# A change to a kernel

A Trainium2 kernel in raw Bass. Each change is traced through the code before it is run; then its result is given, and at the end why.

## The inputs

From the reference program:

~~~python
kernel_name = 'mk_gnn_preln_d4_gnn_r32_5d1252'
~~~

The reference program's inputs, by name, type and shape:

~~~text
x: float32 [3125, 128]
src: int32 [103125]
dst: int32 [103125]
edge_attr_16: float32 [103125, 16]
edge_type_8: int32 [103125]
L0_gnn_W: float32 [128, 256]
L0_gnn_b: float32 [256]
L2_gnn_W_rel: float32 [8, 128, 128]
L2_gnn_W_self_w: float32 [128, 128]
L2_gnn_W_self_b: float32 [128]
L3_gnn_W_lin: float32 [128, 128]
L3_gnn_W_edge: float32 [128, 16]
L3_gnn_att_src: float32 [1, 4, 32]
L3_gnn_att_dst: float32 [1, 4, 32]
L3_gnn_att_edge: float32 [1, 4, 32]
L3_gnn_bias: float32 [128]
L3_gnn_ln_gamma: float32 [128]
L3_gnn_ln_beta: float32 [128]
~~~

## The kernel

This version passes the check below. Parts that the changes do not touch are left out, as marked.

~~~python
import concourse.bass as bass
from concourse import mybir
from contextlib import ExitStack
FP = mybir.dt.float32
BF = mybir.dt.bfloat16
F16 = mybir.dt.float16
U8 = mybir.dt.uint8
I32 = mybir.dt.int32
ALU = mybir.AluOpType
ACT = mybir.ActivationFunctionType
AX = mybir.AxisListType
PE = mybir.EngineType.PE
DVE = mybir.EngineType.DVE
P = 128
N = 3125
D = 128
E = 103125
H, C = 4, 32
ED = 16
R = 8
NB = 26
NPAD = NB * P
K = 26
IT = 31
T = K * IT
HK = K // 2
NQ = 7
RG = 4 * K
G = 8
GL = T - (G - 1) * RG
TAIL = E - (T - 1) * P
PAD_NODE = 25 * P - 1
ARENA = 6 * NPAD + 3 * K * ED + 3 * T * H
BIG = 1.0e37
EPS = 1e-5
W_ALL = 16 * 13
OF = {"gcn": 0, "rel": NB, "att": 2 * NB, "end": 3 * NB}
FULL = N // P
REST = N - FULL * P
NP = K // 2
W = 14
HI = 25
BW = HI * P
SLAB = (12 * P, 13 * P)
def mm(n):
    return n * T
class Ring:
    def __init__(self, name, sem, share):
        self.oh = sem(name + "_onehot_ready")
        self.mm = sem(name + "_tile_added")
        self.ix = sem(name + "_index_chunk_copied")
        self.share = share
        self.g = [sem(f"{name}_gathered{k}") for k in range(K // share)]
    def wait_gathered(self, eng, k, m, i):
        if k % self.share == 0:
            eng.wait_ge(self.g[k // self.share], 16 * self.share * (m * IT + i + 1))
def build(nc, x, src, dst, ea, et, w0, b0, wrel, wself, bself, wlin, wedge, attsrc, attdst, attedge,
          bias, gamma, beta, out):
    ctx = ExitStack()
    with ctx:
        def sb(name, shape, dt=FP):
            return ctx.enter_context(nc.sbuf_tensor(name, shape, dt))
        def sem(name):
            return ctx.enter_context(nc.semaphore(name))
        def dram(name, shape, dt=FP):
            return nc.dram_tensor(name, shape, dt, kind="Internal").ap()
        tab = [dram(f"tab{n}", (NPAD, D)) for n in (0, 1)]
        tab2 = dram("tab2", (NPAD * R, D))
        tab3 = dram("tab3", (NPAD, D))
        tabs = [tab[0], tab[1], tab2, tab3]
        block_lin = dram("block_lin", (T, 2), I32)
        src_lo_row = dram("src_lo_row", (T * P,), BF)
        dst_lo_row = dram("dst_lo_row", (T * P,), BF)
        ends = dram("ends", (5, H, T))
        carries = dram("carries", (2, H, T))
        X = sb("X", [P, NB, D])
        Hn = sb("Hn", [P, NB, D])
        arena = sb("arena", [P, ARENA])
        at = 0
        def carve(n):
            nonlocal at
            at += n
            assert at <= ARENA
            return arena[:, at - n:at]
        agg = carve(NPAD).rearrange("p (b d) -> p b d", d=D)
        cen = carve(NPAD).rearrange("p (b d) -> p b d", d=D)
        oh = carve(K * 256).rearrange("p (k w) -> p k w", w=256)
        xg = carve(K * D).rearrange("p (k d) -> p k d", d=D)
        xw = carve(K * D).rearrange("p (k d) -> p k d", d=D)
        ea_buf = carve(2 * K * ED).rearrange("p (s k f) -> p s k f", s=2, f=ED)
        ea_tmp = carve(K * ED).rearrange("p (k f) -> p k f", f=ED)
        EA = carve(T * H).rearrange("p (i h k) -> p i h k", h=H, k=K)
        SDZM = carve(2 * T * H)
        count = arena[:, ARENA - HI * BW // 4:ARENA].bitcast(U8).rearrange("p (b d) -> p b d", d=BW)
        parts = arena[:, NPAD:NPAD + 3 * NPAD // 2].bitcast(BF).rearrange("p (n d) -> p n d", n=3)
        left = arena[:, NPAD + 3 * NPAD // 2:3 * NPAD]
        slab_at = (0, SLAB[0] // 2)
        slabs = [left[:, slab_at[n]:slab_at[n] + SLAB[n] // 2].bitcast(BF) for n in range(2)]
        deg_row = arena[0:1, 0:BW]
        src_oh = arena[:, 2 * NPAD:2 * NPAD + K * P // 2].bitcast(BF).rearrange("p (k n) -> p k n", k=K)
        pair_at = (0, 2 * NPAD + K * P // 2)
        assert pair_at[1] + NP * HI * W // 2 + K <= ARENA - HI * BW // 4
        slo_buf = arena[:, pair_at[1] + NP * HI * W // 2:pair_at[1] + NP * HI * W // 2 + K]
        pair_oh = [arena[:, a:a + NP * HI * W // 2].bitcast(BF).rearrange("p (s n) -> p s n", s=NP) for a in pair_at]
        sq = oh.rearrange("p k w -> p (k w)")[:, 0:NPAD].rearrange("p (b d) -> p b d", d=D)
        t2_stage = xg.rearrange("p k d -> p (k d)")[:, 0:2 * R * D].rearrange("p (s n) -> p s n", s=2)
        at = 0
        SROW = IT * P
        zt = carve(SROW)
        brk = carve(SROW)
        dt_ = carve(SROW)
        fw = carve(SROW)
        bw = carve(SROW)
        ch = arena[0:H, 0:9 * T].rearrange("h (q t) -> h q t", t=T)
        at = NPAD
        rows = carve(4 * K * P // 2).bitcast(BF).rearrange("p (w s n) -> p w s n", w=2, s=2)
        ohs = carve(NQ * 2 * P).bitcast(BF).rearrange("p (s n) -> p s n", s=NQ)
        ohd = carve(NQ * 2 * P).bitcast(BF).rearrange("p (s n) -> p s n", s=NQ)
        hi_mask = carve(2 * K * NB).rearrange("p (s k b) -> p s k b", s=2, b=NB)
        prod = carve(2 * 4 * NB * H).rearrange("p (s n) -> p s n", s=2)
        sd_two = carve(2 * K * 2 * H).rearrange("p (s k w) -> p s k w", s=2, w=2 * H)
        at = NPAD * 2
        rows_i = [carve(G * P).bitcast(I32).rearrange("p (g e) -> p g e", e=P) for _ in range(3)]
        rows_f = [carve(G * P).rearrange("p (g e) -> p g e", e=P) for _ in range(5)]
        lo_i = carve(G * P).bitcast(I32).rearrange("p (g e) -> p g e", e=P)
        lo_b = [carve(G * P // 2).bitcast(BF).rearrange("p (g e) -> p g e", e=P) for _ in range(2)]
        rel = sb("rel", [P, T])
        hi = sb("hi", [P, T])
        idx = sb("idx", [P, T], I32)
        hidx = sb("hidx", [P, T], I32)
        idx_buf = sb("idx_buf", [P, K], I32)
        SD, ZM = (SDZM[:, n * T * H:(n + 1) * T * H].rearrange("p (i h k) -> p i h k", h=H, k=K) for n in range(2))
        code = sb("code", [P, T])
        slo = sb("slo", [P, T])
        base_row = sb("base_row", [1, T // 2], I32)
        base_f = arena[0:1, 2 * T:2 * T + T // 2]
# ... lines 137 to 148 left out
        part = sb("part", [P, 1])
        wide = sb("wide", [P, 256])
        wide_b = sb("wide_b", [P, 256], BF)
        ident = sb("ident", [P, P])
        ones = sb("ones", [P, P])
# ... lines 154 to 165 left out
        WR = sb("WR", [P, R, D])
        WSn = sb("WSn", [P, D])
        WS = sb("WS", [P, D])
        BS = sb("BS", [1, D])
        WLn = sb("WLn", [P, D])
        WL = sb("WL", [P, D + 2 * H])
        WE = sb("WE", [P, ED])
# ... lines 173 to 176 left out
        U = sb("U", [P, H, ED])
        vecs = sb("vecs", [P, 3, D])
        ssrc = sb("ssrc", [P, NB, H])
        sdst = sb("sdst", [P, NB + 1, H])
        den = sb("den", [P, NB, H])
# ... lines 182 to 194 left out
        ps = ctx.enter_context(nc.psum_tensor("ps", [P, 4096], FP))
        BK = 512
# ... lines 197 to 202 left out
        s_io = sem("iotas_written")
        s_v = sem("vector_steps")
        s_a = sem("scalar_steps")
        s_t = sem("index_turned")
        s_tc = sem("index_copied")
        s_scr = sem("index_scratch_written")
        s_b0 = sem("block_row_loaded")
        s_pe0 = sem("weights_turned")
        slow, main = Ring("slow", sem, HK), Ring("main", sem, 1)
        s_z = sem("psum_zeroed")
        s_acc_free = sem("psum_read")
        s_tabw = sem("table_written")
        s_tabr = sem("table_ready")
        s_ea = [sem(f"edge_attr_loaded{k}") for k in range(2)]
        s_eau = sem("edge_attr_used")
        s_xw = sem("rows_weighted")
        s_st = sem("block_staged")
        s_tp = sem("block_turned")
        s_lt = sem("turned_copied")
        s_mo = sem("block_multiplied")
        s_of = sem("block_taken")
        s_ae = sem("act_block_out")
        s_t2 = [sem(f"tab2_block_written{k}") for k in range(2)]
        s_row = [sem(f"lo_rows_loaded{k}") for k in range(2)]
        s_rowu = sem("lo_rows_used")
        s_qoh = sem("quad_onehots")
        s_qmm = sem("quad_picked")
        s_qd = sem("quad_reduced")
        s_pass_a = sem("pass_a_done")
        s_zs = sem("scores_staged")
        s_zt = sem("scores_turned")
        s_ztc = sem("scores_turned_copied")
        s_dt = sem("dst_rows_loaded")
        s_ends = sem("ends_moved")
        s_out = sem("out_written")
        s_et = sem("edge_term_steps")
        s_ae0 = sem("gelu_block")
        s_xb = sem("block_added")
        s_hm = sem("hi_mask_written")
        s_pr = sem("quad_steps")
        s_qd = sem("quad_psum_read")
        s_eb = sem("weights_staged")
        s_base = sem("pair_bases_loaded")
        s_bc = sem("pair_bases_spread")
        s_cnt0 = sem("counts_zeroed")
        s_po = sem("pair_onehots")
        s_so = sem("source_onehots")
        s_slo = sem("source_columns_copied")
        s_pm = sem("pair_multiplied")
        s_pa = sem("pair_added")
        s_sl = [sem(f"slab_ready{n}") for n in range(2)]
        s_su = [sem(f"slab_used{n}") for n in range(2)]
        s_tot = sem("degrees_turned")
        s_flag = sem("flag_written")
        s_sv = sem("vector_steps_slow")
        s_dense = sem("dense_sums_done")
        s_split = [sem(f"table_split{n}") for n in range(2)]
        s_tabs = sem("slow_table_ready")
        s_prod = sem("quad_masked")
        s_sdc = sem("two_blocks_read")
        s_rq = sem("reduced")
        s_ect = sem("ends_turned")
        s_held = sem("pool_waits_over")
        zmf = ZM[:, :, :, :].rearrange("p i h k -> p (i h k)")
        eaf = EA[:, :, :, :].rearrange("p i h k -> p (i h k)")
        ready = {m: sem("ready_" + m) for m in (
            "pads_set index_rows index_cols att weights c0 c0_var h0 ln0_sq ln0_std deg sqrt_deg table0 agg0 "
            "c1 c1_var ln1_sq ln1_std table1 c2 c2_var ln2_sq ln2_std h2 c3 c3_var ln3_sq ln3_std h3 table3 "
            "dst_pads ends_cols ends carries carries_read alpha exp c4 c4_var ln4_sq ln4_std elu_min elu_exp "
            "score_tables weights3 bases counted deg_row parts0 parts1 final").split()}
        block = ctx.enter_context(nc.Block())
        class Steps:
            def __init__(self, eng, s):
                self.eng, self.sem, self.n = eng, s, 0
            def __call__(self, ins):
                ins.then_inc(self.sem, 1)
                self.n += 1
                self.eng.wait_ge(self.sem, self.n)
        def take_flag(eng):
            eng.wait_ge(s_flag, 1)
            return eng.value_load(flag[0:1, 0:1], min_val=0, max_val=1)
        @block.sync
        def _(sp):
# ... lines 286 to 316 left out
            for g in range(G):
                n = RG if g < G - 1 else GL
                sp.dma_start(block_lin[g * RG:g * RG + n, :], b0_lin[0:n, g, :]).then_inc(s_scr, 16)
            for row, b in ((src_lo_row, lo_b[0]), (dst_lo_row, lo_b[1])):
# ... lines 321 to 328 left out
            def write_table(n, mark):
                sp.wait_ge(ready[mark], 1)
                sp.dma_start(tabs[n].rearrange("(b p) d -> p b d", p=P), agg[:, :, :]).then_inc(s_tabr, 16)
            def slow_table(n, mark):
                sp.wait_ge(ready[mark], 1)
                sp.dma_start(tabs[n].rearrange("(b p) d -> p b d", p=P), agg[:, :, :]).then_inc(s_tabs, 16)
# ... lines 335 to 338 left out
            t2 = tab2.rearrange("(b p r) d -> b p (r d)", p=P, r=R)
            with sp.Fori(0, NB // 2) as i:
                for s in range(2):
                    sp.wait_ge(s_of, OF["rel"] + 2 * i + s + 3)
                    sp.dma_start(t2[bass.ds(2 * i + s, 1), :, :].rearrange("o p n -> (o p) n"), t2_stage[:, s, :]).then_inc(s_t2[s], 16)
            def edge_chunk(i, s, tiles):
                sp.dma_start(ea_buf[:, s, 0:tiles, :],
                             ea[bass.ds(i * (K * P), tiles * P), :].rearrange("(k p) f -> p k f", p=P)
                             ).then_inc(s_ea[s], 16)
            with sp.Fori(0, IT // 2) as j:
                for s in range(2):
                    sp.wait_ge(s_eau, 2 * j + s + 1)
                    edge_chunk(2 * j + s, s, K)
            sp.wait_ge(s_eau, IT)
            edge_chunk(IT - 1, 0, K - 1)
            sp.dma_start(ea_buf[0:TAIL, 0, K - 1, :], ea[(T - 1) * P:E, :]).then_inc(s_ea[0], 16)
            write_table(3, "table3")
            def lo_rows(i, s):
                for w, row in enumerate((src_lo_row, dst_lo_row)):
                    sp.dma_start(rows[:, w, s, :], row[bass.ds(i * (K * P), K * P)]
                                 .rearrange("(o n) -> o n", o=1).broadcast_to([P, K * P])).then_inc(s_row[s], 16)
            sp.wait_ge(ready["table3"], 1)
            with sp.Fori(0, IT // 2) as j:
                for s in range(2):
                    sp.wait_ge(s_rowu, 2 * j + s + 1)
                    lo_rows(2 * j + s, s)
# ... lines 365 to 392 left out
        def _(pool):
# ... lines 394 to 397 left out
            pool.memset(zero_w[:, :], 0.0).then_inc(s_io, 1)
            pool.iota(io_c[:, :], [[1, HI * W]], base=0, channel_multiplier=0).then_inc(s_io, 1)
            pool.memset(ones_b[:, :], 1.0).then_inc(s_io, 1)
            pool.wait_ge(ready["index_cols"], 1)
            pool.wait_ge(s_scr, 16 * (G + 4))
            pool.memset(count.rearrange("p b d -> p (b d)").bitcast(I32), 0).then_inc(s_cnt0, 1)
            pool.wait_ge(ready["h0"], 1)
            pool.sem_inc(s_so, 1)
            with pool.Fori(0, IT) as i:
                pool.wait_ge(s_so, NP * i + 1)
                pool.tensor_copy(slo_buf[:, :], slo[:, bass.ds(i * K, K)]).then_inc(s_slo, 1)
                pool.wait_ge(s_slo, i + 1)
                pool.sem_inc(s_held, 1)
                for p in range(NP):
                    pool.wait_ge(s_pm, NP * i + p + 1)
                    pool.sem_inc(s_held, 1)
                    for k in (2 * p, 2 * p + 1):
                        last = pool.tensor_scalar(src_oh[:, k, :], wide_b[:, 0:P], slo_buf[:, k:k + 1], None, ALU.is_equal)
                    last.then_inc(s_so, 1)
            def gather(r, n, m, table, indices):
                with pool.Fori(0, IT) as i:
                    for half in range(2):
                        pool.wait_ge(r.mm, mm(n) + i * K + HK * (half + 1))
                        pool.sem_inc(s_held, 1)
                        pool.tensor_copy(idx_buf[:, half * HK:(half + 1) * HK],
                                         indices[:, bass.ds(i * K + half * HK, HK)]).then_inc(r.ix, 1)
                        pool.wait_ge(r.ix, 2 * IT * m + 2 * i + half + 1)
                        pool.sem_inc(s_held, 1)
                        for k in range(half * HK, (half + 1) * HK):
                            pool.indirect_dma_start(
                                out=xg[:, k, :], out_offset=None, in_=table,
                                in_offset=bass.IndirectOffsetOnAxis(ap=idx_buf[:, k:k + 1], axis=0)
                            ).then_inc(r.g[k // r.share], 16)
            fits = take_flag(pool)
            with pool.If(fits == 0):
                for n in range(2):
                    pool.wait_ge(s_tabs, 16 * (n + 1))
                    gather(slow, n + 1, n, tabs[n], idx)
            for t in s_t2:
                pool.wait_ge(t, 16 * (NB // 2))
            gather(main, 0, 0, tab2, hidx)
            pool.wait_ge(s_tabr, 16)
            pool.wait_ge(ready["alpha"], 1)
            gather(main, 1, 1, tab3, idx)
        @block.scalar
        def _(act):
            step = Steps(act, s_a)
            def mark(name):
                act.sem_inc(ready[name], 1)
            def std(v_mark, name):
                act.wait_ge(ready[v_mark], 1)
                step(act.activation(sq, cen, ACT.Square))
                mark(name + "_sq")
                act.wait_ge(ready[v_mark + "_var"], 1)
                step(act.activation(st[:, 3, :], st[:, 2, :], ACT.Sqrt))
                mark(name + "_std")
            def turn_blocks(n, source, mark_v, mm_used):
                act.wait_ge(ready[mark_v], 1)
                def pair(i, first=False):
# ... lines 457 to 466 left out
                    if n == 1:
                        for s in range(2):
                            act.wait_ge(s_mo, NB + 2 * i + s + 1)
                            if not first:
                                act.wait_ge(s_t2[s], 16 * i)
                            act.activation(t2_stage[:, s, 512:1024],
                                           ps[:, (3 * s + 1) * BK:(3 * s + 2) * BK], ACT.Copy).then_inc(s_ae, 1)
                pair(0, True)
                with act.Fori(1, NB // 2) as i:
                    pair(i)
            act.sem_inc(s_ztc, 2)
            def cast_slabs(n):
                with act.Fori(0, HI) as b:
                    act.wait_ge(s_su[0], n * HI + b + 1)
                    act.activation(slabs[0], count[:, bass.ds(b, 1), 0:SLAB[0]].rearrange("p o d -> p (o d)"),
                                   ACT.Copy).then_inc(s_sl[0], 1)
# ... lines 483 to 501 left out
            def out_z(i, s):
                act.wait_ge(s_zt, i + 1)
                act.activation(zt[0:RG, bass.ds(i * P, P)], ps[0:RG, s * BK:s * BK + P], ACT.Copy).then_inc(s_ztc, 1)
            def out_m(i, s):
                act.wait_ge(s_zt, IT + i + 1)
                act.activation(ZM[:, bass.ds(i, 1), :, :].rearrange("p o h k -> p (o h k)"),
                               ps[:, s * BK:s * BK + RG], ACT.Copy).then_inc(s_ztc, 1)
# ... lines 509 to 532 left out
        def _(dve):
            step = Steps(dve, s_v)
            def mark(name):
                dve.sem_inc(ready[name], 1)
            def tt(o, a, b, op):
                step(dve.tensor_tensor(o, a, b, op))
            def ts(o, a, s1, s2, op0, op1=None):
                if op1 is None:
                    step(dve.tensor_scalar(o, a, s1, None, op0))
                else:
                    step(dve.tensor_scalar(o, a, s1, s2, op0, op1))
            def split3(parts, a, left):
                for n in range(3):
                    source = a if n == 0 else left
                    step(dve.tensor_copy(parts[:, n, :], source))
                    if n < 2:
                        tt(left, source, parts[:, n, :], ALU.subtract)
            def across(ap, n=D):
                return ap.unsqueeze(2).broadcast_to([ap.shape[0], ap.shape[1], n])
            def layernorm(name, mark_c):
                source = X if name != "ln4" else agg
                step(dve.tensor_reduce(st[:, 0, :], source[:, :, :], AX.X, ALU.add))
                ts(st[:, 1, :], st[:, 0, :], 1.0 / D, None, ALU.mult)
                tt(cen, source[:, :, :], across(st[:, 1, :]), ALU.subtract)
                mark(mark_c)
                dve.wait_ge(ready[name + "_sq"], 1)
                step(dve.tensor_reduce(st[:, 0, :], sq, AX.X, ALU.add))
                ts(st[:, 2, :], st[:, 0, :], 1.0 / D, EPS, ALU.mult, ALU.add)
                mark(mark_c + "_var")
                dve.wait_ge(ready[name + "_std"], 1)
                step(dve.reciprocal(st[:, 5, :], st[:, 3, :]))
                tt(cen, cen, across(st[:, 5, :]), ALU.mult)
            dve.sem_inc(s_of, 2)
            dve.sem_inc(s_qd, 7)
            dve.sem_inc(s_pa, NP)
            dve.sem_inc(s_eau, 2)
            dve.sem_inc(s_rowu, 2)
            for n in range(3):
                step(dve.memset(rows_i[n][:, :, :], 0 if n == 2 else PAD_NODE))
            step(dve.memset(X[:, :, :], 0.0))
            step(dve.memset(b0_row[:, :, :, :], 0))
            mark("pads_set")
            step(dve.memset(head[:, :], 0.0))
            for h in range(H):
                step(dve.memset(head[h * C:(h + 1) * C, h:h + 1], 1.0))
# ... lines 578 to 580 left out
            step(dve.tensor_copy(part[:, :], io_p[:, :]))
            step(dve.tensor_copy(wide[:, :], io_w[:, :]))
            step(dve.tensor_copy(wide_b[:, :], io_w[:, :]))
            ts(ident[:, :], wide[:, 0:P], part[:, 0:1], None, ALU.is_equal)
            dve.wait_ge(s_rows, 16 * 9)
            di, si, ti = (r[0:RG, :, :] for r in rows_i)
# ... lines 587 to 605 left out
            mark("index_rows")
            for n, o in enumerate((rel, idx, hidx, hi, code)):
                for g in range(G):
                    m = RG if g < G - 1 else GL
# ... lines 610 to 622 left out
            tt(inside[:, :], inside[:, :], in_tmp, ALU.mult)
            step(dve.scalar_tensor_tensor(code[:, :], hi[:, :], float(W), code[:, :], ALU.mult, ALU.add))
            step(dve.scalar_tensor_tensor(code[:, :], code[:, :], 1.0, inside[:, :], ALU.add, ALU.mult))
            ts(code[:, :], code[:, :], 1.0, None, ALU.subtract)
# ... lines 627 to 644 left out
            def onehots(r, n, i, k):
                if k % HK == 0:
                    dve.wait_ge(r.mm, mm(n) + i * K + k + HK)
                dve.tensor_scalar(oh[:, k, :], wide[:, :], rel[:, bass.ds(i * K + k, 1)], None,
                                  ALU.is_equal).then_inc(r.oh, 1)
            def load_bases(i, p):
                n = min(4, NP - p)
                return nc.values_load_multi_w_load_instructions(
                    base_row[0:1, bass.ds(i * NP + p, n)],
                    engines=(DVE,), min_val=0, max_val=N - 1,
                    skip_runtime_bounds_check_because="destinations are nodes")[1]
            def pair_onehots(i, p):
                dve.wait_ge(s_pm, NP * i + p + 1)
                for k in (2 * p, 2 * p + 1):
                    last = dve.tensor_scalar(pair_oh[k % 2][:, p, :], wide_c[:, :], code[:, bass.ds(i * K + k, 1)], None,
                                             ALU.is_equal)
                last.then_inc(s_po, 1)
            def add_pair(i, p, regs):
                dve.wait_ge(s_pm, NP * i + p + 1 + NP)
                dve.wait_ge(s_pa, NP * i + p + NP)
                window = count[:, :, bass.ds(regs[p % 4], W)]
                dve.tensor_tensor(window, window, ps[:, (p % 8) * BK:(p % 8) * BK + HI * W].rearrange("p (b w) -> p b w", w=W),
                                  ALU.add).then_inc(s_pa, 1)
            dve.wait_ge(s_cnt0, 1)
            with dve.Fori(0, IT) as i:
                for p in range(NP + 2):
                    if p < NP:
                        pair_onehots(i, p)
                    if p >= 2:
                        if (p - 2) % 4 == 0:
                            regs = load_bases(i, p - 2)
                        add_pair(i, p - 2, regs)
            dve.wait_ge(s_pa, NP + T // 2)
            mark("counted")
            def cast_slabs(n, done):
                with dve.Fori(0, HI) as b:
                    dve.wait_ge(s_su[1], n * HI + b + 1)
                    dve.tensor_copy(slabs[1], count[:, bass.ds(b, 1), SLAB[0]:BW].rearrange("p o d -> p (o d)")
                                    ).then_inc(s_sl[1], 1)
                dve.wait_ge(s_dense, done)
            cast_slabs(0, 1)
            step(dve.tensor_copy(deg_row, ps[0:1, 0:BW]))
            mark("deg_row")
            step(dve.tensor_reduce(total[:, :], deg_row, AX.X, ALU.add))
            step(dve.tensor_scalar(flag[:, :], total[:, :], float(E), None, ALU.is_equal))
            dve.wait_ge(s_tot, 1)
            step(dve.tensor_copy(deg[:, :], small[:, 0:NB]))
            dve.sem_inc(s_flag, 1)
            fits = take_flag(dve)
            with dve.If(fits == 0):
                with dve.Fori(0, IT) as i:
                    for k in range(K):
                        onehots(slow, 0, i, k)
# ... lines 698 to 733 left out
            def edge_term(i, s):
                for h in range(H):
                    c = 2 * h
                    dve.tensor_tensor(ea_tmp, ea_buf[:, s, :, :],
                                      U[:, h, :].unsqueeze(1).broadcast_to([P, K, ED]), ALU.mult).then_inc(s_et, 1)
                    dve.wait_ge(s_et, 8 * i + c + 1)
                    dve.tensor_reduce(EA[:, bass.ds(i, 1), h, :].rearrange("p o k -> p (o k)"), ea_tmp, AX.X, ALU.add).then_inc(s_et, 1)
                    dve.wait_ge(s_et, 8 * i + c + 2)
                dve.sem_inc(s_eau, 1)
            def take_sums(factor):
                tt(agg, acc[:, 0:NPAD].rearrange("p (b d) -> p b d", d=D), across(factor), ALU.mult)
# ... lines 745 to 763 left out
            def take_relations(i, first=False):
                for s in range(2):
                    dve.wait_ge(s_mo, NB + 2 * i + s + 1)
                    if not first:
                        dve.wait_ge(s_t2[s], 16 * i)
                    dve.tensor_copy(cen[:, bass.ds(2 * i + s, 1), :].rearrange("p o d -> p (o d)"),
                                    ps[:, (3 * s + 2) * BK:(3 * s + 2) * BK + D]).then_inc(s_xb, 1)
                    dve.tensor_copy(t2_stage[:, s, 0:512], ps[:, 3 * s * BK:(3 * s + 1) * BK]).then_inc(s_xb, 1)
                    dve.wait_ge(s_xb, NB + 4 * i + 2 * s + 2)
                    dve.wait_ge(s_ae, 2 * i + s + 1)
                    dve.sem_inc(s_of, 1)
            take_relations(0, True)
            with dve.Fori(1, NB // 2) as i:
                take_relations(i)
            with dve.Fori(0, IT // 2) as j:
                for s in range(2):
                    for k in range(K):
# ... lines 781 to 794 left out
            mark("h3")
            with dve.Fori(0, NB // 2) as i:
                for s in range(2):
                    b = bass.ds(2 * i + s, 1)
# ... lines 799 to 801 left out
                    dve.tensor_copy(sdst[:, b, :].rearrange("p o d -> p (o d)"), o[:, D:D + H]).then_inc(s_xb, 1)
                    dve.tensor_copy(ssrc[:, b, :].rearrange("p o d -> p (o d)"), o[:, D + H:D + 2 * H]).then_inc(s_xb, 1)
                    dve.wait_ge(s_xb, 3 * NB + 6 * i + 3 * s + 3)
                    dve.sem_inc(s_of, 1)
            dve.wait_ge(s_of, OF["end"] + 2)
            mark("table3")
            split3(ssrc3, ssrc[:, :, :].rearrange("p b h -> p (b h)"), split_tmp[:, 0:NB * H])
            split3(sdst3, sdst[:, :, :].rearrange("p b h -> p (b h)"), split_tmp[:, :])
            mark("score_tables")
            def build(i, q, s):
                n = 4 if q < NQ - 1 else 2
                cols = slice(q * 4 * P, q * 4 * P + n * P)
                for o, w in ((ohs, 0), (ohd, 1)):
                    ins = dve.tensor_scalar(o[:, q, 0:n * P], rows[:, w, s, cols], part[:, 0:1], None, ALU.is_equal)
                ins.then_inc(s_qoh, 1)
            def pick(i, q, s):
                n = 4 if q < NQ - 1 else 2
                dve.wait_ge(s_qmm, NQ * i + q + 1)
                bank = ps[:, q * BK:(q + 1) * BK]
                pr = prod[:, q % 2, 0:n * NB * H].rearrange("p (k b h) -> p k b h", b=NB, h=H)
                dve.tensor_tensor(pr, bank[:, 0:n * NB * H].rearrange("p (k b h) -> p k b h", b=NB, h=H),
                                  hi_mask[:, s, 4 * q:4 * q + n, :].unsqueeze(3).broadcast_to([P, n, NB, H]),
                                  ALU.mult).then_inc(s_prod, 1)
                dve.tensor_copy(sd_two[:, s, 4 * q:4 * q + n, :],
                                bank[:, 4 * NB * H:4 * NB * H + n * 2 * H].rearrange("p (k w) -> p k w", w=2 * H)).then_inc(s_qd, 1)
                dve.wait_ge(s_prod, NQ * i + q + 1)
                dve.tensor_reduce(ZM[:, bass.ds(i, 1), :, 4 * q:4 * q + n].rearrange("p o h k -> p (o k) h"),
                                  pr.rearrange("p k b h -> p k h b"), AX.X, ALU.add).then_inc(s_rq, 1)
            def pass_a_step(i, s, j, more=True):
                dve.tensor_tensor(hi_mask[:, s, :, :],
                                  hi[:, bass.ds(i * K, K)].unsqueeze(2).broadcast_to([P, K, NB]),
                                  wide[:, 0:NB].unsqueeze(1).broadcast_to([P, K, NB]), ALU.is_equal).then_inc(s_hm, 1)
                dve.tensor_scalar(in_block[:, s, 0, :], rel[:, bass.ds(i * K, K)], float(P), None, ALU.is_lt).then_inc(s_hm, 1)
                dve.tensor_scalar(in_block[:, s, 1, :], rel[:, bass.ds(i * K, K)], float(P), None, ALU.is_ge).then_inc(s_hm, 1)
                if more:
                    dve.wait_ge(s_row[1 - s], 32 * (j + s) + 32)
                dve.wait_ge(s_hm, 3 * i + 3)
                for q in range(NQ):
                    pick(i, q, s)
                    if more:
                        build(i + 1, q, 1 - s)
                dve.wait_ge(s_qd, NQ * (i + 2))
                two = sd_two[:, s, :, :].rearrange("p k (w h) -> p w h k", w=2)
                for w in range(2):
                    dve.tensor_tensor(two[:, w], two[:, w],
                                      in_block[:, s, w, :].unsqueeze(1).broadcast_to([P, H, K]), ALU.mult).then_inc(s_pr, 1)
                if more:
                    dve.wait_ge(s_qoh, NQ * (i + 2))
                    dve.sem_inc(s_rowu, 1)
                dve.wait_ge(s_pr, 3 * i + 2)
                dve.tensor_tensor(SD[:, bass.ds(i, 1), :, :].rearrange("p o h k -> p (o h) k"),
                                  two[:, 0], two[:, 1], ALU.add).then_inc(s_pr, 1)
            dve.wait_ge(s_row[0], 32)
            for q in range(NQ):
                build(0, q, 0)
            dve.wait_ge(s_qoh, NQ)
            dve.sem_inc(s_rowu, 1)
            with dve.Fori(0, IT // 2) as j:
                for s in range(2):
                    pass_a_step(2 * j + s, s, j)
            pass_a_step(IT - 1, 0, IT // 2, more=False)
            dve.wait_ge(s_pr, 3 * IT)
            dve.wait_ge(s_rq, 7 * IT)
            dve.wait_ge(s_tabr, 16)
            tt(EA[:, :, :, :], EA[:, :, :, :], ZM[:, :, :, :], ALU.add)
            step(dve.memset(dt_.bitcast(I32)[0:RG, (IT - 1) * P:IT * P], PAD_NODE))
            mark("dst_pads")
            def from_scores(i, s):
                return dve.tensor_copy(stage[:, s, 0:RG], EA[:, bass.ds(i, 1), :, :].rearrange("p o h k -> p (o h k)"))
            def from_maxima(i, s):
                return dve.tensor_copy(stage[0:RG, s, :], bw[0:RG, bass.ds(i * P, P)])
            def stage_all(copy, base):
                for s in range(2):
                    copy(s, s).then_inc(s_zs, 1)
                with dve.Fori(1, IT // 2) as j:
                    for s in range(2):
                        dve.wait_ge(s_zt, base + 2 * j + s - 1)
                        copy(2 * j + s, s).then_inc(s_zs, 1)
                dve.wait_ge(s_zt, base + IT - 2)
                copy(IT - 1, 0).then_inc(s_zs, 1)
# ... lines 882 to 897 left out
            step(dve.tensor_tensor_scan(bw[0:RG, ::-1], brk[0:RG, ::-1], zt[0:RG, ::-1], -BIG, ALU.add, ALU.max))
            step(dve.tensor_copy(ends_sb[:, 0, :].unsqueeze(2), f3[:, :, P - 1:P]))
            step(dve.tensor_copy(ends_sb[:, 1, :].unsqueeze(2), w3[:, :, 0:1]))
            tt(ends_sb[:, 2, :].unsqueeze(2), d3[:, :, 0:1], d3[:, :, P - 1:P], ALU.is_equal)
            step(dve.tensor_copy(ends_sb[:, 3, :].unsqueeze(2), d3[:, :, 0:1]))
            step(dve.tensor_copy(ends_sb[:, 4, :].unsqueeze(2), d3[:, :, P - 1:P]))
            mark("ends_cols")
            dve.wait_ge(s_ect, 1)
# ... lines 906 to 964 left out
            def over_blocks(n):
                return vecs[:, n, :].unsqueeze(1).broadcast_to([P, NB, D])
# ... lines 967 to 979 left out
        def _(pe):
# ... lines 981 to 1004 left out
            def load_blocks(i, k):
                return nc.values_load_multi_w_load_instructions(
                    b0_row[0:1, bass.ds(i, 1), k:k + 4, :].rearrange("p o k w -> p (o k w)"),
                    engines=(PE,), min_val=0, max_val=NB - 2,
                    skip_runtime_bounds_check_because="blocks are below NB - 1")[1]
            def zero_psum():
                for b in range(8):
                    last = pe.matmul(ps[:, b * BK:(b + 1) * BK], zero_w[:, :], zeros[:, :], start=True, stop=True)
            def add_block(k, b, w, kind):
                one = oh[:, k, w * P:(w + 1) * P]
                if kind == "count":
                    return pe.matmul(small[:, bass.ds(b + w, 1)], one, ones[:, 0:1],
                                     start=False, stop=False, skip_group_check=True)
                last = pe.matmul(acc[:, bass.ds(b * P + w * P, P)], one, (xw if kind == "weighted" else xg)[:, k, :],
                                 start=False, stop=False, skip_group_check=True)
                if kind == "weighted":
                    last = pe.matmul(small[:, bass.ds(b * (3 * H) + w * (3 * H), 3 * H)],
                                     oh_b[:, k, w * P:(w + 1) * P], e3_buf[:, k // HK, k % HK, :],
                                     start=False, stop=False, skip_group_check=True)
                return last
# ... lines 1025 to 1044 left out
            def with_counts(n, product):
                zero_psum()
                with pe.Fori(0, HI) as b:
                    row = nc.tensor.snap(b * P)
                    for h in range(2):
                        pe.wait_ge(s_sl[h], n * HI + b + 1)
                        last = product(h, row)
                        last.then_inc(s_su[h], 1)
            def degrees(h, row):
                for c in range(0, SLAB[h], BK):
                    n = min(BK, SLAB[h] - c)
                    o = h * SLAB[0] + c
                    last = pe.matmul(ps[0:1, o:o + n], ones_b[:, :], slabs[h][:, c:c + n], start=False, stop=False,
                                     skip_group_check=True)
                return last
            def sums(h, row):
                for c in range(0, SLAB[h], P):
                    o = h * SLAB[0] + c
                    for m in range(3):
                        last = pe.matmul(acc[:, o:o + P], slabs[h][:, c:c + P], parts[:, m, bass.ds(row, P)],
                                         start=False, stop=False, skip_group_check=True)
                return last
            def sum_neighbours(n):
                with pe.If(fits > 0):
                    pe.wait_ge(ready[f"parts{n}"], 1)
                    with_counts(n + 1, sums)
                    pe.drain().then_inc(s_dense, 1)
                with pe.If(fits == 0):
                    add_tiles(slow, n + 1, n, "rows")
            def multiply_blocks(n, bank_of, product):
                with pe.Fori(0, NB // 2) as i:
                    for s in range(2):
                        pe.wait_ge(s_st, NB * n + 2 * i + s + 1)
                        pe.transpose(turned[s], stage[:, s, :], ident[:, :]).then_inc(s_tp, 1)
                    for s in range(2):
                        pe.wait_ge(s_lt, NB * n + 2 * i + s + 1)
                        pe.wait_ge(s_of, NB * n + 2 * i + s + 1)
                        product(s, bank_of * s * BK).then_inc(s_mo, 1)
            def gcn(s, o):
                pe.matmul(ps[:, o:o + 2 * D], ones[0:1, :], B0[:, :], start=True, stop=False)
                return pe.matmul(ps[:, o:o + 2 * D], lt[:, s, :], W0[:, :], start=False, stop=True)
            def relations(s, o):
                for c in range(2):
                    pe.matmul(ps[:, o + c * BK:o + (c + 1) * BK], lt[:, s, :],
                              WR[:, 4 * c:4 * c + 4, :].rearrange("p r d -> p (r d)"), start=True, stop=True)
                pe.matmul(ps[:, o + 2 * BK:o + 2 * BK + D], ones[0:1, :], BS[:, :], start=True, stop=False)
                return pe.matmul(ps[:, o + 2 * BK:o + 2 * BK + D], lt[:, s, :], WS[:, :], start=False, stop=True)
            def attention(s, o):
                return pe.matmul(ps[:, o:o + D + 2 * H], lt[:, s, :], WL[:, :], start=True, stop=True)
            with pe.Fori(0, IT) as i:
                for p in range(NP):
                    pe.wait_ge(s_so, NP * i + p + 2)
                    pe.wait_ge(s_po, NP * i + p + 1)
                    free = NP * i + p + 1 + (8 if p < NP - 8 else 0 if p < 8 else NP - 8)
                    pe.wait_ge(s_pa, free)
                    for k in range(2):
                        last = pe.matmul(ps[:, (p % 8) * BK:(p % 8) * BK + HI * W], src_oh[:, 2 * p + k, :],
                                         pair_oh[k][:, p, :], start=(k == 0), stop=(k == 1))
                    last.then_inc(s_pm, 1)
            pe.wait_ge(ready["counted"], 1)
            with_counts(0, degrees)
# ... lines 1106 to 1126 left out
            pe.wait_ge(s_of, OF["end"] + 2)
            with pe.Fori(0, IT) as i:
                for q in range(NQ):
                    n = 4 if q < NQ - 1 else 2
                    regs = load_blocks(i, 4 * q)
                    pe.wait_ge(s_qoh, NQ * i + q + 1)
                    pe.wait_ge(s_qd, NQ * i + q + 1)
                    for kk in range(n):
                        o = q * BK + kk * NB * H
                        for part3 in range(3):
                            pe.matmul(ps[:, o:o + NB * H], ohs[:, q, kk * P:(kk + 1) * P], ssrc3[:, part3, :],
                                      start=(part3 == 0), stop=(part3 == 2))
                        o = q * BK + 4 * NB * H + kk * 2 * H
                        b = nc.tensor.snap(regs[2 * kk] * H)
                        for part3 in range(3):
                            last = pe.matmul(ps[:, o:o + 2 * H], ohd[:, q, kk * P:(kk + 1) * P],
                                             sdst3[:, part3, bass.ds(b, 2 * H)], start=(part3 == 0), stop=(part3 == 2))
                    last.then_inc(s_qmm, 1)
            def turn(base, cols):
                def one(i, s):
                    pe.wait_ge(s_zs, base + i + 1)
                    pe.wait_ge(s_ztc, base + i + 1)
                    if cols:
                        pe.transpose(ps[0:RG, s * BK:s * BK + P], stage[:, s, 0:RG], ident[:, :]).then_inc(s_zt, 1)
                    else:
                        pe.transpose(ps[:, s * BK:s * BK + RG], stage[0:RG, s, :], ident[0:RG, 0:RG]).then_inc(s_zt, 1)
                with pe.Fori(0, IT // 2) as j:
                    for s in range(2):
                        one(2 * j + s, s)
                one(IT - 1, 0)
            pe.wait_ge(s_qd, NQ + NQ * IT)
            turn(0, True)
            pe.wait_ge(ready["ends_cols"], 1)
# ... lines 1160 to 1169 left out
_INS = ['x', 'src', 'dst', 'edge_attr_16', 'edge_type_8', 'L0_gnn_W', 'L0_gnn_b', 'L2_gnn_W_rel', 'L2_gnn_W_self_w',
        'L2_gnn_W_self_b', 'L3_gnn_W_lin', 'L3_gnn_W_edge', 'L3_gnn_att_src', 'L3_gnn_att_dst', 'L3_gnn_att_edge',
        'L3_gnn_bias', 'L3_gnn_ln_gamma', 'L3_gnn_ln_beta']
_OUTS = [((3125, 128), 'float32')]
def kernel(**inputs):
# ... lines 1175 to 1180 left out
    for name in _INS:
        a = _np.ascontiguousarray(inputs[name])
        arrays[f"in_{name}_dram"] = a
        args.append(nc.dram_tensor(f"in_{name}_dram", a.shape, _mybir.dt.from_np(a.dtype), kind="ExternalInput").ap())
    for i, (shape, dtype) in enumerate(_OUTS):
        dt = _mybir.dt.from_np(_np.dtype(dtype))
        args.append(nc.dram_tensor(f"out_{i}_dram", shape, dt, kind="ExternalOutput").ap())
# ... lines 1188 to 1192 left out
~~~

## The check

Each version is built for the chip and then run in the instruction-level simulator with its race detector on. The run must end, and the outputs must be finite and agree with the reference within bounds. A version can fail by a data race, a semaphore race, a deadlock, NaN or inf, wrong values, a read of memory that it has not written, or a refusal by the build. The simulator fills memory that was never written with NaN and refuses most reads of bytes that still belong to an earlier tile. The race detector takes semaphore waits and drains, with what follows from them, as order. Queue order serves between TensorE's matmuls and transposes, except in the row-tile case below; on another engine it does not order a compute instruction's write after an earlier compute instruction's read, whatever the distance. It also counts as data races, when nothing orders them, two engines on one PSUM bank and 32-partition quadrant, reads included; two matmuls from different row tiles of one tiling mode into one bank and quadrant; and two Pool instructions in which different Q7 cores both read or both write the same 16 partitions, the cores being counted from each operand's start partition. A wait on an engine's compute instruction covers its earlier compute instructions. Most reads of SBUF or PSUM bytes last written under another tensor's name are refused, padding included.

## Change 1, to the kernel above

~~~diff
--- before.py
+++ after.py
@@ -25,6 +25,7 @@
 T = K * IT
 HK = K // 2
 NQ = 7
+NM = 4
 RG = 4 * K
 G = 8
 GL = T - (G - 1) * RG
@@ -41,6 +42,8 @@
 W = 14
 HI = 25
 BW = HI * P
+BY_DVE = (4, 10)
+BY_POOL = [p for p in range(NP) if p not in BY_DVE]
 SLAB = (12 * P, 13 * P)
 def mm(n):
     return n * T
@@ -67,6 +70,7 @@
         tab = [dram(f"tab{n}", (NPAD, D)) for n in (0, 1)]
         tab2 = dram("tab2", (NPAD * R, D))
         tab3 = dram("tab3", (NPAD, D))
+        score_tab = dram("score_tab", (NPAD, H))
         tabs = [tab[0], tab[1], tab2, tab3]
         block_lin = dram("block_lin", (T, 2), I32)
         src_lo_row = dram("src_lo_row", (T * P,), BF)
@@ -116,9 +120,10 @@
         rows = carve(4 * K * P // 2).bitcast(BF).rearrange("p (w s n) -> p w s n", w=2, s=2)
         ohs = carve(NQ * 2 * P).bitcast(BF).rearrange("p (s n) -> p s n", s=NQ)
         ohd = carve(NQ * 2 * P).bitcast(BF).rearrange("p (s n) -> p s n", s=NQ)
-        hi_mask = carve(2 * K * NB).rearrange("p (s k b) -> p s k b", s=2, b=NB)
+        hi_mask = carve(2 * 4 * NM * NB).rearrange("p (s k b) -> p s k b", s=2, b=NB)
         prod = carve(2 * 4 * NB * H).rearrange("p (s n) -> p s n", s=2)
         sd_two = carve(2 * K * 2 * H).rearrange("p (s k w) -> p s k w", s=2, w=2 * H)
+        sg = carve((NQ - NM) * 4 * H).rearrange("p (q k h) -> p q k h", k=4, h=H)
         at = NPAD * 2
         rows_i = [carve(G * P).bitcast(I32).rearrange("p (g e) -> p g e", e=P) for _ in range(3)]
         rows_f = [carve(G * P).rearrange("p (g e) -> p g e", e=P) for _ in range(5)]
@@ -209,9 +214,6 @@
         s_b0 = sem("block_row_loaded")
         s_pe0 = sem("weights_turned")
         slow, main = Ring("slow", sem, HK), Ring("main", sem, 1)
-        s_z = sem("psum_zeroed")
-        s_acc_free = sem("psum_read")
-        s_tabw = sem("table_written")
         s_tabr = sem("table_ready")
         s_ea = [sem(f"edge_attr_loaded{k}") for k in range(2)]
         s_eau = sem("edge_attr_used")
@@ -227,8 +229,6 @@
         s_rowu = sem("lo_rows_used")
         s_qoh = sem("quad_onehots")
         s_qmm = sem("quad_picked")
-        s_qd = sem("quad_reduced")
-        s_pass_a = sem("pass_a_done")
         s_zs = sem("scores_staged")
         s_zt = sem("scores_turned")
         s_ztc = sem("scores_turned_copied")
@@ -258,8 +258,10 @@
         s_dense = sem("dense_sums_done")
         s_split = [sem(f"table_split{n}") for n in range(2)]
         s_tabs = sem("slow_table_ready")
+        s_stab = sem("score_table_ready")
+        s_sgi = sem("score_indices_copied")
+        s_sg = [sem(f"scores_gathered{q}") for q in range(NQ - NM)]
         s_prod = sem("quad_masked")
-        s_sdc = sem("two_blocks_read")
         s_rq = sem("reduced")
         s_ect = sem("ends_turned")
         s_held = sem("pool_waits_over")
@@ -352,6 +354,8 @@
             sp.wait_ge(s_eau, IT)
             edge_chunk(IT - 1, 0, K - 1)
             sp.dma_start(ea_buf[0:TAIL, 0, K - 1, :], ea[(T - 1) * P:E, :]).then_inc(s_ea[0], 16)
+            sp.wait_ge(ready["table3"], 1)
+            sp.dma_start(score_tab.rearrange("(b p) h -> p b h", p=P), ssrc[:, :, :]).then_inc(s_stab, 16)
             write_table(3, "table3")
             def lo_rows(i, s):
                 for w, row in enumerate((src_lo_row, dst_lo_row)):
@@ -404,11 +408,11 @@
             pool.wait_ge(ready["h0"], 1)
             pool.sem_inc(s_so, 1)
             with pool.Fori(0, IT) as i:
-                pool.wait_ge(s_so, NP * i + 1)
+                pool.wait_ge(s_so, len(BY_POOL) * i + 1)
                 pool.tensor_copy(slo_buf[:, :], slo[:, bass.ds(i * K, K)]).then_inc(s_slo, 1)
                 pool.wait_ge(s_slo, i + 1)
                 pool.sem_inc(s_held, 1)
-                for p in range(NP):
+                for p in BY_POOL:
                     pool.wait_ge(s_pm, NP * i + p + 1)
                     pool.sem_inc(s_held, 1)
                     for k in (2 * p, 2 * p + 1):
@@ -436,6 +440,20 @@
             for t in s_t2:
                 pool.wait_ge(t, 16 * (NB // 2))
             gather(main, 0, 0, tab2, hidx)
+            pool.wait_ge(s_stab, 16)
+            with pool.Fori(0, IT) as i:
+                for q in range(NM, NQ):
+                    n = 4 if q < NQ - 1 else 2
+                    pool.wait_ge(s_rq, NQ * i + q + 1)
+                    pool.sem_inc(s_held, 1)
+                    pool.tensor_copy(idx_buf[:, 4 * q:4 * q + n], idx[:, bass.ds(i * K + 4 * q, n)]).then_inc(s_sgi, 1)
+                    pool.wait_ge(s_sgi, (NQ - NM) * i + q - NM + 1)
+                    pool.sem_inc(s_held, 1)
+                    for k in range(n):
+                        pool.indirect_dma_start(
+                            out=sg[:, q - NM, k, :], out_offset=None, in_=score_tab,
+                            in_offset=bass.IndirectOffsetOnAxis(ap=idx_buf[:, 4 * q + k:4 * q + k + 1], axis=0)
+                        ).then_inc(s_sg[q - NM], 16)
             pool.wait_ge(s_tabr, 16)
             pool.wait_ge(ready["alpha"], 1)
             gather(main, 1, 1, tab3, idx)
@@ -565,6 +583,7 @@
             dve.sem_inc(s_of, 2)
             dve.sem_inc(s_qd, 7)
             dve.sem_inc(s_pa, NP)
+            dve.sem_inc(s_rq, NQ)
             dve.sem_inc(s_eau, 2)
             dve.sem_inc(s_rowu, 2)
             for n in range(3):
@@ -656,6 +675,8 @@
             def pair_onehots(i, p):
                 dve.wait_ge(s_pm, NP * i + p + 1)
                 for k in (2 * p, 2 * p + 1):
+                    if p in BY_DVE:
+                        dve.tensor_scalar(src_oh[:, k, :], wide_b[:, 0:P], slo[:, bass.ds(i * K + k, 1)], None, ALU.is_equal)
                     last = dve.tensor_scalar(pair_oh[k % 2][:, p, :], wide_c[:, :], code[:, bass.ds(i * K + k, 1)], None,
                                              ALU.is_equal)
                 last.then_inc(s_po, 1)
@@ -812,25 +833,32 @@
                 n = 4 if q < NQ - 1 else 2
                 cols = slice(q * 4 * P, q * 4 * P + n * P)
                 for o, w in ((ohs, 0), (ohd, 1)):
+                    if w == 0 and q >= NM:
+                        continue
                     ins = dve.tensor_scalar(o[:, q, 0:n * P], rows[:, w, s, cols], part[:, 0:1], None, ALU.is_equal)
                 ins.then_inc(s_qoh, 1)
             def pick(i, q, s):
                 n = 4 if q < NQ - 1 else 2
                 dve.wait_ge(s_qmm, NQ * i + q + 1)
                 bank = ps[:, q * BK:(q + 1) * BK]
-                pr = prod[:, q % 2, 0:n * NB * H].rearrange("p (k b h) -> p k b h", b=NB, h=H)
-                dve.tensor_tensor(pr, bank[:, 0:n * NB * H].rearrange("p (k b h) -> p k b h", b=NB, h=H),
-                                  hi_mask[:, s, 4 * q:4 * q + n, :].unsqueeze(3).broadcast_to([P, n, NB, H]),
-                                  ALU.mult).then_inc(s_prod, 1)
+                if q < NM:
+                    pr = prod[:, q % 2, :].rearrange("p (k b h) -> p k b h", b=NB, h=H)
+                    dve.tensor_tensor(pr, bank[:, 0:4 * NB * H].rearrange("p (k b h) -> p k b h", b=NB, h=H),
+                                      hi_mask[:, s, 4 * q:4 * q + 4, :].unsqueeze(3).broadcast_to([P, 4, NB, H]),
+                                      ALU.mult).then_inc(s_prod, 1)
                 dve.tensor_copy(sd_two[:, s, 4 * q:4 * q + n, :],
                                 bank[:, 4 * NB * H:4 * NB * H + n * 2 * H].rearrange("p (k w) -> p k w", w=2 * H)).then_inc(s_qd, 1)
-                dve.wait_ge(s_prod, NQ * i + q + 1)
-                dve.tensor_reduce(ZM[:, bass.ds(i, 1), :, 4 * q:4 * q + n].rearrange("p o h k -> p (o k) h"),
-                                  pr.rearrange("p k b h -> p k h b"), AX.X, ALU.add).then_inc(s_rq, 1)
+                scores = ZM[:, bass.ds(i, 1), :, 4 * q:4 * q + n].rearrange("p o h k -> p (o k) h")
+                if q < NM:
+                    dve.wait_ge(s_prod, NM * i + q + 1)
+                    dve.tensor_reduce(scores, pr.rearrange("p k b h -> p k h b"), AX.X, ALU.add).then_inc(s_rq, 1)
+                else:
+                    dve.wait_ge(s_sg[q - NM], 16 * n * (i + 1))
+                    dve.tensor_copy(scores, sg[:, q - NM, 0:n, :]).then_inc(s_rq, 1)
             def pass_a_step(i, s, j, more=True):
                 dve.tensor_tensor(hi_mask[:, s, :, :],
-                                  hi[:, bass.ds(i * K, K)].unsqueeze(2).broadcast_to([P, K, NB]),
-                                  wide[:, 0:NB].unsqueeze(1).broadcast_to([P, K, NB]), ALU.is_equal).then_inc(s_hm, 1)
+                                  hi[:, bass.ds(i * K, 4 * NM)].unsqueeze(2).broadcast_to([P, 4 * NM, NB]),
+                                  wide[:, 0:NB].unsqueeze(1).broadcast_to([P, 4 * NM, NB]), ALU.is_equal).then_inc(s_hm, 1)
                 dve.tensor_scalar(in_block[:, s, 0, :], rel[:, bass.ds(i * K, K)], float(P), None, ALU.is_lt).then_inc(s_hm, 1)
                 dve.tensor_scalar(in_block[:, s, 1, :], rel[:, bass.ds(i * K, K)], float(P), None, ALU.is_ge).then_inc(s_hm, 1)
                 if more:
@@ -861,7 +889,7 @@
                     pass_a_step(2 * j + s, s, j)
             pass_a_step(IT - 1, 0, IT // 2, more=False)
             dve.wait_ge(s_pr, 3 * IT)
-            dve.wait_ge(s_rq, 7 * IT)
+            dve.wait_ge(s_rq, NQ + NQ * IT)
             dve.wait_ge(s_tabr, 16)
             tt(EA[:, :, :, :], EA[:, :, :, :], ZM[:, :, :, :], ALU.add)
             step(dve.memset(dt_.bitcast(I32)[0:RG, (IT - 1) * P:IT * P], PAD_NODE))
@@ -1093,7 +1121,8 @@
                 return pe.matmul(ps[:, o:o + D + 2 * H], lt[:, s, :], WL[:, :], start=True, stop=True)
             with pe.Fori(0, IT) as i:
                 for p in range(NP):
-                    pe.wait_ge(s_so, NP * i + p + 2)
+                    if p in BY_POOL:
+                        pe.wait_ge(s_so, len(BY_POOL) * i + BY_POOL.index(p) + 2)
                     pe.wait_ge(s_po, NP * i + p + 1)
                     free = NP * i + p + 1 + (8 if p < NP - 8 else 0 if p < 8 else NP - 8)
                     pe.wait_ge(s_pa, free)
@@ -1133,7 +1162,7 @@
                     pe.wait_ge(s_qd, NQ * i + q + 1)
                     for kk in range(n):
                         o = q * BK + kk * NB * H
-                        for part3 in range(3):
+                        for part3 in range(3 if q < NM else 0):
                             pe.matmul(ps[:, o:o + NB * H], ohs[:, q, kk * P:(kk + 1) * P], ssrc3[:, part3, :],
                                       start=(part3 == 0), stop=(part3 == 2))
                         o = q * BK + 4 * NB * H + kk * 2 * H
~~~

### Trace

1. Hunks in order.
- `NM = 4`, `BY_DVE = (4, 10)`, and `BY_POOL`, which is 0-3, 5-9, 11, 12: 11 entries.
- New DRAM `score_tab` (3328, 4).
- `hi_mask` shrinks to 16 tiles per slot, and `sg` [P, 3, 4, 4] is carved after `sd_two`.
- Six semaphore declarations go (the first `s_qd` among them). `s_stab`, `s_sgi` and three `s_sg` come.
- SP copies `ssrc` to `score_tab` after "table3".
- Pool builds only the 11 pairs' `src_oh`, and gains a loop that gathers scores into `sg` for quads 4-6 through `idx_buf`.
- DVE primes `s_rq` with 7, builds `src_oh` for pairs 4 and 10, skips `ohs` for q >= 4, and takes quads 4-6 from `sg`. The final `s_rq` wait becomes 7 + 217.
- PE drops its `s_so` wait for pairs 4 and 10, and drops the source-score matmuls for q >= 4.

2. Names and semaphores. The first `s_qd` was rebound later by `s_qd = sem("quad_psum_read")`, so the surviving one is the one used. No printed line uses `s_z`, `s_acc_free`, `s_tabw`, `s_pass_a` or `s_sdc`. Six out, five in. `BY_POOL` follows `NP` in module order.

3. Arena columns of the carve.
- The start is 3328. `rows` 6656 gives 9984, `ohs` and `ohd` 1792 each give 13568, `hi_mask` 2*16*26 = 832 gives 14400.
- `prod` 832 gives 15232, `sd_two` 416 gives 15648, `sg` 48 gives 15696. The old end was 16168, so nothing grows.
- `xg` spans 13312 to 16640, so `sg` lies inside `xg`. `fw` spans 11904 to 15872 and covers `sg` too. Both overlaps are taken up in step 8.

4. Pool's pair counts.
- `s_so` starts at 1. At i=0 Pool waits 1, and its 11 pairs bring it to 12. At i=1 it waits 11+1 = 12, and at i=30 it waits 331. These are exact, so `slo_buf` is overwritten only after the previous one-hots have finished.
- PE for p=0, i=0 waits 2. For p=5 (index 4) it waits 6, which is the fifth Pool pair. For p=12 (index 10) it waits 12. At i=30, p=12 it waits 342 = 1 + 11*31. Each names the pair it needs.

5. DVE's pairs 4 and 10: does PE see finished `src_oh`?
- The two `src_oh` writes precede the `last` that raises `s_po`, and a wait on an engine's compute instruction covers its earlier compute instructions. PE waits `s_po` >= 13i+p+1.
- Overwriting: `dve.wait_ge(s_pm, NP * i + p + 1)` comes first. `add_pair` waits the same plus NP for the current pair, so `s_pm` is primed with 13 and this wait means the previous trip's pair p was multiplied. The priming line is left out, but Pool relies on the same value.
- Pool and DVE write different k columns: 8, 9, 20, 21 for DVE.

6. Is DVE early for that region at i=0?
- Pool waits "h0"; DVE has no printed wait in this loop. The slots lie at 6656+512 = 7168 to 7296 and at 7936 to 8064, inside `sq` and `rows_i`.
- ACT's `sq` write is followed by DVE's wait on "ln0_sq". DVE received `rows_i` through `s_rows`. DVE already writes `pair_oh[1]` from 8320, also inside `sq` and `rows_i[1]`.
- Lines 627 to 644, where h0 is handled, are left out. No printed line gives another user of 7168 to 8064 at this point.
- Operands: bf16 input, bf16 output and an fp32 [P,1] scalar in SBUF, which the Trainium skill's VectorE page allows. The dynamic column matches the form used for `code`.

7. Score table.
- SP waits "table3", marked after DVE waited `s_xb` for every `ssrc` copy, then writes all 3328 rows as row b*128+p. Pool waits `s_stab` >= 16, the full count of that single DMA, as the DMA page of the Trainium skill requires.
- Is the index right? `idx` indexes `tab3`, whose rows are laid out the same way, and column i*K+4q+k is tile 4q+k of chunk i. The old route picked low part by one-hot and high part by `hi` from the same `ssrc`. `PAD_NODE` 3199 is in range, and its row was computed as before.

8. Is `sg` free when first gathered into?
- The `xg` readers and writers of `gather(main, 0, ...)` feed the sums that DVE takes before h3, and so before "table3". `add_tiles` is left out, but h3 cannot follow without those sums. The `t2_stage` DMAs were waited by Pool itself.
- `idx_buf` readers from that gather had completed for the same reason.
- After the loop, `gather(main, 1, ...)` waits "alpha", and `fw` is written after DVE's `s_rq` wait of 224. Every `sg` read raises `s_rq`: 7 + 31*7 = 224. Closed.

9. The gather loop by hand.
- `s_rq` starts at 7. At i=0 Pool waits 5, 6, 7, all met. `s_sgi` waits are 1, 2, 3, each right after its copy. Four DMAs go on `s_sg[0]`, four on `s_sg[1]`, two on `s_sg[2]`.
- DVE waits 64, 64, 32 for i=0. These are full totals, because Pool cannot issue the next batch on that semaphore before `s_rq` reaches the copy's count.
- At i=1, q=4 Pool waits 12 = 7 + 5, which is DVE's fifth increment, the copy out of `sg[:, 0]`. At i=15 it waits 110 = 7+98+5. At i=30, q=6 it waits 217 = 7+203+7.
- The same wait frees `idx_buf` columns 16-19, 20-23 and 24-25, since DVE had waited for the DMAs that read them.

10. Could Pool and DVE wait on each other? DVE (i, q=5) needs Pool (i, q=5), which needs DVE (i-1, q=5), already past. Pool (i+1, q=4) comes after all of Pool's chunk i. SP's new DMA needs only "table3", as the following table write did. There is no cycle.

11. `prod` reuse on DVE, where queue order does not cover a write after a read.
- Slots for q=0..3 are 0, 1, 0, 1. The product for q=2 overwrites what reduce(0) read, and pick(1)'s wait `s_prod` >= 4i+2 covers reduce(0), issued before product(1).
- Next chunk, q=0: the wait on product(3) covers reduce(2). For q=1, the wait on product(0) of that chunk covers reduce(3). The count `NM * i + q + 1` fits four increments per chunk, ending at 124.

12. `hi_mask` is [P, 16, 26] and read at 4q to 4q+4 with q <= 3. `sg[:, q - NM, 0:n, :]` is [P, n, 4], the shape of `scores`. For q=6 n=2, and the unwritten k=2,3 are not read.

13. PE for q >= 4. `range(0)` skips the group, and `last` comes from the `ohd` matmuls, which start with `start=True`. DVE reads only columns from 416 of that bank. `build` sets `ins` through `ohd`. PE still waits `s_qd`, raised by the `sd_two` copy, so the bank is free. Nothing reads the missing columns.

14. Later writes to `ssrc`, if any on DVE, follow `s_sg`, which follows Pool's `s_stab` wait, which follows SP's read of `ssrc`.

15. Weighing. No printed line leads to a fault. The riskiest access is the gather into `sg` inside `xg` with reused `idx_buf`. `pool.wait_ge(s_rq, NQ * i + q + 1)` closes it per trip, and `pool.wait_ge(s_stab, 16)` at the start. Remaining risk sits in the left-out lines around h0. The forecast is that the version passes.

Verdict before the run: it passes the check (chance of passing: 88 in 100).

### Result

The version passed the check.

## Why change 1 passed

A near version produced NaN or inf:

~~~text
NonfiniteError: arena has 28 nan elements, 0.1708984375%
~~~

From that version to this one:

~~~diff
--- before.py
+++ after.py
@@ -44,4 +44,5 @@
 BW = HI * P
 BY_DVE = (4, 10)
+BY_POOL = [p for p in range(NP) if p not in BY_DVE]
 SLAB = (12 * P, 13 * P)
 def mm(n):
@@ -408,12 +409,9 @@
             pool.sem_inc(s_so, 1)
             with pool.Fori(0, IT) as i:
-                pool.wait_ge(s_so, NP * i + 1)
+                pool.wait_ge(s_so, len(BY_POOL) * i + 1)
                 pool.tensor_copy(slo_buf[:, :], slo[:, bass.ds(i * K, K)]).then_inc(s_slo, 1)
                 pool.wait_ge(s_slo, i + 1)
                 pool.sem_inc(s_held, 1)
-                for p in range(NP):
-                    if p in BY_DVE:
-                        pool.sem_inc(s_so, 1)
-                        continue
+                for p in BY_POOL:
                     pool.wait_ge(s_pm, NP * i + p + 1)
                     pool.sem_inc(s_held, 1)
@@ -1124,5 +1122,6 @@
             with pe.Fori(0, IT) as i:
                 for p in range(NP):
-                    pe.wait_ge(s_so, NP * i + p + 2)
+                    if p in BY_POOL:
+                        pe.wait_ge(s_so, len(BY_POOL) * i + BY_POOL.index(p) + 2)
                     pe.wait_ge(s_po, NP * i + p + 1)
                     free = NP * i + p + 1 + (8 if p < NP - 8 else 0 if p < 8 else NP - 8)
~~~

The easiest place to break is the count that tells PE a Pool-built `src_oh` is finished. In the near version Pool ran `pool.sem_inc(s_so, 1)` for pairs 4 and 10. That increment belongs to no engine instruction, so it could fire while the `tensor_scalar` of pair 3 was still running. At i=0, `s_so` is 1, plus 3 for pairs 0 to 2, plus that increment: 5. PE's wait for pair 3, `NP * i + p + 2`, is also 5, so PE could read the unfinished one-hot. Pair 9 before 10 has the same gap.

The message counts 28 NaN as 0.1708984375%, so the operand has 16384 elements, the size of one `src_oh[:, k, :]` (128 by 128). Which pair it was is not named. The bare increment can also run ahead of pairs 0 to 2 and then meet one of their waits, so any pair from 0 to 3 fits, as do pairs from 5 to 9 before the second increment. The NaN point to the first trip, since later the slots hold old one-hots; earlier fp32 contents of the arena read as bf16 can be NaN, which is inferred.

The passing version skips the two pairs, so in the loop only `last.then_inc(s_so, 1)` raises the count. PE waits `len(BY_POOL) * i + BY_POOL.index(p) + 2`: 5 for pair 3, met only when that one-hot completes. Pairs 4 and 10 are covered by `s_po`.

The deciding rule is the Trainium skill's, on its PSUM page: an increment by a sequencer instruction, with no wait or drain of that engine between, signals no completion of engine work ahead of it; one attached to the producer does. The near version was not run on a chip.

The trace in hindsight. Step 4 decided it, with step 5: the `s_so` counts recompute (12, 331, 342) and each wait names its pair. Step 4 did not state that in the loop every increment hangs on a finished `tensor_scalar`, which is what the near version lacked; step 15 ranked the `sg` gather as riskiest instead. Step 6 is false as worded: "DVE has no printed wait in this loop". `pair_onehots` waits on `s_pm` and `add_pair` on `s_pm` and `s_pa`; only a wait on "h0" is missing. Step 5 rested on the unprinted priming of `s_pm`, step 6 on the unprinted h0 lines, step 8 on `add_tiles`. The pass settles those doubts for the simulator only.

To carry over. When some of a loop's producers move to another engine, check that no bare `sem_inc` fills their place in a semaphore that a consumer counts, and recount the waits over the producers that remain.
